# A change to a kernel

A Trainium2 kernel in raw Bass. Each change is traced through the code before it is run; then its result is given, and at the end why.

## The inputs

From the reference program:

~~~python
kernel_name = 'mk_gnn_ffn_d1_gnn_r8_fc1e0b'
~~~

The reference program's inputs, by name, type and shape:

~~~text
x: float32 [12500, 256]
src: int32 [200000]
dst: int32 [200000]
edge_weight: float32 [200000]
L0_gnn_c1_w1: float32 [256, 256]
L0_gnn_c1_b1: float32 [256]
L0_gnn_c1_w2: float32 [256, 256]
L0_gnn_c1_b2: float32 [256]
L0_gnn_c1_g: float32 [256]
L0_gnn_c1_b: float32 [256]
L0_gnn_bn1_g: float32 [256]
L0_gnn_bn1_b: float32 [256]
L0_gnn_c2_w1: float32 [256, 256]
L0_gnn_c2_b1: float32 [256]
L0_gnn_c2_w2: float32 [256, 256]
L0_gnn_c2_b2: float32 [256]
L0_gnn_c2_g: float32 [256]
L0_gnn_c2_b: float32 [256]
L0_gnn_bn2_g: float32 [256]
L0_gnn_bn2_b: float32 [256]
L0_ffn_Wr: float32 [256, 8]
L0_ffn_br: float32 [8]
L0_ffn_W1: float32 [8, 256, 256]
L0_ffn_b1: float32 [8, 256]
L0_ffn_g1: float32 [8, 256]
L0_ffn_be1: float32 [8, 256]
L0_ffn_m1: float32 [8, 256]
L0_ffn_v1: float32 [8, 256]
L0_ffn_W2: float32 [8, 256, 256]
L0_ffn_b2: float32 [8, 256]
L0_ffn_g2: float32 [8, 256]
L0_ffn_be2: float32 [8, 256]
L0_ffn_m2: float32 [8, 256]
L0_ffn_v2: float32 [8, 256]
L0_ffn_Wo: float32 [8, 256, 256]
L0_ffn_bo: float32 [8, 256]
~~~

## The kernel

This version passes the check below. Parts that the changes do not touch are left out, as marked.

~~~python
def build(nc, a, out):
    import math
    import concourse.bass as bass
    from concourse import mybir
    from contextlib import ExitStack
    fp32, f32r, i32 = mybir.dt.float32, mybir.dt.float32r, mybir.dt.int32
    ALU, ACT, AX = mybir.AluOpType, mybir.ActivationFunctionType, mybir.AxisListType
    P = 128
    N, C = a["x"].shape
    E = a["src"].shape[0]
    NX = a["L0_ffn_Wr"].shape[1]
    KC = C // P
    TPC = 4
    CH = TPC * P
    NCH = -(-N // CH)
    ET = -(-E // P)
    GT = 4
    GE = GT * P
    NG = -(-E // GE)
    GB = -(-NG // P)
    GW = GB * P
    TW = NG + NG % 2
    NB = -(-N // P)
# ... lines 24 to 29 left out
    USED = [[3, 2, 1, 0], [3, 2, 1, 0, 4]]
    RUNS = [(m, n, w, win) for w, runs in SHEETS for m, n, win in runs]
    SEGS, SHEET = [], []
# ... lines 33 to 40 left out
    SHEET_S = [sum(count for count, w in SHEET[:i]) for i in range(len(SHEET) + 1)]
    FGL = [SEG_G[SHEET_S[len(used)]] for used in USED]
    FG = FGL[1]
    FB = -(-FG // P)
    FR = [min(P, FG - b * P) for b in range(FB)]
    seg_of = [k for k, (n, w, win) in enumerate(SEGS) for _ in range(n)]
    SLOPE, FLOOR = 5, 15
# ... lines 48 to 73 left out
    def sem(name):
        return top.enter_context(nc.semaphore(name))
# ... lines 76 to 97 left out
    ZERO_Q = [q + 5 for q in HOT_Q]
# ... lines 99 to 113 left out
    with top:
        ident = sb(top, "ident", [P, P])
# ... lines 116 to 118 left out
        ones_row = sb(top, "ones_row", [1, P])
# ... lines 120 to 150 left out
        src_col = sb(edges, "src_col", [P, GT * TW], i32)
        rel_col = sb(edges, "rel_col", [P, GT * TW])
        ew_col = sb(edges, "ew_col", [P, GT * TW])
        base_row = sb(edges, "base_row", [1, GW], i32)
        lane = sb(edges, "lane", [P, P])
        far = sb(edges, "far", [1, 1], i32)
        seg_i = sb(edges, "seg_i", [1, len(SEGS)], i32)
        key_col = sb(edges, "key_col", [P, GT * FG])
        low_col = sb(edges, "low_col", [P, GT * FG])
# ... lines 160 to 165 left out
        def first_layer():
            with ExitStack() as s:
# ... lines 168 to 171 left out
                raw = {"src": in_agg(0, i32), "dst": in_agg(1, i32), "ew": in_agg(2)}
                src_f, dst_f = in_agg(3), in_agg(4)
                col_row, rel_row, past_row, key_row, high_row, low_row = (
                    agg[:, 1, i * FB * GE:(i + 1) * FB * GE].rearrange("p (b e) -> p b e", e=GE) for i in range(6))
                high_i = agg[:, 1, 6 * FB * GE:7 * FB * GE].bitcast(i32).rearrange("p (b e) -> p b e", e=GE)
# ... lines 177 to 180 left out
                past_c = sb(s, "past_c", [P, FB])
# ... lines 182 to 185 left out
                seg_row = sb(s, "seg_row", [1, FB * P])
                last_row, win_row = sb(s, "last_row", [1, FB * P]), sb(s, "win_row", [1, FB * P])
                seg_c, shift_c = sb(s, "seg_c", [P, 3 * FB]), sb(s, "shift_c", [P, FB])
                tile_min, window_f = sb(s, "tile_min", [P, FB * GT]), sb(s, "window_f", [P, FB * GT])
                window_i = sb(s, "window_i", [P, FB * GT], i32)
                group_min = sb(s, "group_min", [P, GB])
                group_max = sb(s, "group_max", [P, GB])
                span = sb(s, "span", [P, 1])
                limit = sb(s, "limit", [P, GB])
                base_i = sb(s, "base_i", [GB, P], i32)
                prow = [sb(s, f"prow{i}", [P, P]) for i in range(3)]
                brow = sb(s, "brow", [1, 2 * C])
                X = [sb(s, f"a_x{i}", [P, TPC, C]) for i in range(3)]
# ... lines 199 to 202 left out
                pT = [ps(s, f"a_pt{i}", [P, KC * CH]) for i in range(2)]
# ... lines 204 to 206 left out
                cent_a, cent_v = sem("a_cent_a"), sem("a_cent_v")
                turned, evac = sem("a_turned"), sem("a_evac")
                init, clear = sem("init"), sem("clear")
# ... lines 210 to 233 stand in the diff
                bounds = [(ready[c] + 1, (c + 1) * CH) for c in range(FRONT_C[0], NCH - 1) if ready[c] + 1 < NG]
                least_of_groups = [(FGL[0], bounds[0][0], 0)] + [
                    (lo, hi, node) for (lo, node), (hi, _) in zip(bounds, bounds[1:] + [(NG, N)]) if hi > lo]
                full_blocks, last_groups, last_edges = NG // P, E // GE - (NG // P) * P, E % GE
                n_index = 1 + bool(last_groups) + bool(last_edges)
                with nc.Block() as block:
                    @block.sync
                    def _(g):
                        def load(c):
# ... lines 243 to 245 left out
                            for j, k, r, d in rows(a["x"], c):
                                g.dma_start(X[c % 3][0:r, j:j + k, :], d).then_inc(rows_in[c % 3], 16)
# ... lines 248 to 261 left out
                    def _(g):
                        g.memset(ident[:, :], 0.0).then_inc(init, 1)
                        g.wait_ge(init, 1)
                        g.affine_select(out=ident[:, :], in_=ident[:, :], compare_op=ALU.not_equal, fill=1.0, base=0,
                                        pattern=[[-1, P]], channel_multiplier=1).then_inc(init, 1)
                        g.memset(eps_ln[:, :], LN_EPS).then_inc(init, 1)
                        g.memset(eps_ffn[:, :], FFN_EPS).then_inc(init, 1)
                        g.memset(wr_raw[:, :, :], 0.0).then_inc(init, 1)
                        g.memset(br_col[:, :], 0.0).then_inc(init, 1)
                        g.memset(ones_row[:, :], 1.0).then_inc(init, 1)
                        g.iota(lane[:, :], pattern=[[1, P]], base=0, channel_multiplier=0,
                               allow_small_or_imprecise_dtypes=True).then_inc(init, 1)
                        g.memset(one_col[:, :], 1.0).then_inc(init, 1)
                        g.memset(zero_col[:, :], 0.0).then_inc(init, 1)
# ... lines 276 to 284 left out
                        ins.then_inc(init, 1)
# ... lines 286 to 292 left out
                        g.wait_ge(clear, 3)
                        for n, dram, landed in (("src", a["src"], src_in), ("dst", a["dst"], dst_in),
                                                ("ew", a["edge_weight"], ew_in)):
                            lo = full_blocks * P * GE
                            g.dma_start(raw[n][:, 0:full_blocks, :],
                                        dram[0:lo].rearrange("(b p e) -> p b e", p=P, e=GE)).then_inc(landed, 16)
                            if last_groups:
                                g.dma_start(raw[n][0:last_groups, GB - 1, :],
                                            dram[lo:lo + last_groups * GE].rearrange("(p e) -> p e", e=GE)).then_inc(landed, 16)
                            if last_edges:
                                lo += last_groups * GE
                                g.dma_start(raw[n][last_groups:last_groups + 1, GB - 1, 0:last_edges],
                                            dram[lo:E].rearrange("(p e) -> p e", p=1)).then_inc(landed, 16)
                                if n == "dst":
                                    need = GE - last_edges
                                    g.dma_start(raw[n][last_groups:last_groups + 1, GB - 1, last_edges:GE],
                                                dram[E - need:E].rearrange("(p e) -> p e", p=1)).then_inc(landed, 16)
                        g.wait_ge(init, 6)
                        g.dma_start(bo_sb[:, :], a["L0_ffn_bo"]).then_inc(par_in, 16)
                        g.dma_start(br_col[0:NX, :], a["L0_ffn_br"].rearrange("(p n) -> p n", n=1)).then_inc(par_in, 16)
                        g.dma_start(wr_raw[:, :, 0:NX], a["L0_ffn_Wr"].rearrange("(k p) n -> p k n", p=P)).then_inc(par_in, 16)
                        for i, n in enumerate(conv_names):
                            g.dma_start(prow[2][KC * i:KC * (i + 1), :],
                                        a[n].rearrange("(m p) -> m p", p=P)).then_inc(par_in, 16)
                        for layer in range(2):
                            for i, n in enumerate(("g", "b", "be", "m", "v")):
# ... lines 319 to 324 stand in the diff
                        g.dma_start(w1[:, :, :], conv_weight("w1", 0)).then_inc(w1_in, 16)
                        for l in range(2):
                            g.dma_start(brow[0:1, l * C:(l + 1) * C],
                                        a[f"L0_gnn_c{l + 1}_b1"].rearrange("(p n) -> p n", p=1)).then_inc(bias_in, 16)
                        g.wait_ge(init, 4)
                        for i in range(NCH + 4):
                            c = i - 2
                            if 0 <= c < NCH:
                                g.wait_ge(turned, c + 1)
                                if c >= 2:
                                    g.wait_ge(prod, c - 1)
                                nn = nodes(c)
# ... lines 337 to 342 stand in the diff
                                if c >= 2:
                                    g.wait_ge(turned, c - 1)
                                for j, r in tiles(c)[0:TPC - 1]:
                                    ins = g.activation(Y[c % 2][0:r, j, :], X[c % 3][0:r, j, :], ACT.Identity,
# ... lines 347 to 356 left out
                            if c < NCH:
                                g.wait_ge(aggr, c + 1)
                                for j, k, r in groups(c):
                                    v = mv_of(c)[0:r, j:j + k, 1]
# ... lines 361 to 367 stand in the diff
                                g.wait_ge(idx, SEG)
# ... lines 369 to 392 stand in the diff
                            g.memset(raw[n][:, GB - 1, :], 0).then_inc(clear, 1)
                        for i in range(NCH + 4):
                            c = i - 1
                            if 0 <= c < NCH:
                                if c >= 2:
                                    g.wait_ge(turned, c - 1)
                                if len(tiles(c)) == TPC:
                                    j, r = tiles(c)[TPC - 1]
                                    g.tensor_scalar(Y[c % 2][0:r, j, :], X[c % 3][0:r, j, :], mv_of(c)[0:r, j, 0:1], None,
                                                    ALU.subtract).then_inc(cent_v, 1)
# ... lines 403 to 408 left out
                            if 0 <= c < NCH:
# ... lines 410 to 415 left out
                                for j, r in tiles(c):
                                    ins = g.scalar_tensor_tensor(
                                        H[c % 3][0:r, j, :], pH[c % 2][0:r, j, :], mv_of(c)[0:r, j, 1:2], b1_all[0][0:r, :],
                                        ALU.mult, ALU.add)
                                ins.then_inc(biased, 1)
                            c = i
                            if c < NCH:
                                g.wait_ge(rows_in[c % 3], dma_value(c, 3))
                                for j, r in tiles(c):
                                    ins = g.bn_stats(ST[c % 2][0:r, j, :], X[c % 3][0:r, j, :])
# ... lines 426 to 431 left out
                                for j, k, r in groups(c):
                                    ins = g.tensor_scalar(mv_of(c)[0:r, j:j + k, 2], mv_of(c)[0:r, j:j + k, 0], -1.0, None, ALU.mult)
                                ins.then_inc(minus, 1)
                            if i == 1:
                                flat = pH[1][:, :, :].rearrange("p j n -> p (j n)")
                                g.wait_ge(side_p, BIASES)
                                for l in range(2):
# ... lines 439 to 468 stand in the diff
                                                    flat[0:1, SEG_G[k]:SEG_G[k + m]].rearrange("o (m n) -> o m n", n=n), AX.X, ALU.min)
                                if FG < FB * P:
                                    g.tensor_copy(seg_row[:, FG:FB * P], flat[0:1, FG:FB * P])
                                g.tensor_copy(base_f[:, :], flat[0:GB, 0:P]).then_inc(idx, 1)
                                g.wait_ge(idx, GMIN)
                                for (m, n, w, win), k in zip(RUNS, RUN_S):
                                    g.tensor_copy(seg_row[:, SEG_G[k]:SEG_G[k + m]].rearrange("o (m n) -> o m n", n=n),
                                                  seg_min[:, k:k + m].unsqueeze(2).broadcast_to([1, m, n]))
                                g.tensor_copy(base_i[:, :], base_f[:, :])
# ... lines 478 to 530 stand in the diff
                                for layer in range(2):
                                    ins = g.tensor_reduce(least[:, 1 + layer:2 + layer], seg_min[:, 0:SHEET_S[len(USED[layer])]], AX.X, ALU.max)
                                ins.then_inc(late, 1)
                                g.wait_ge(late, 2)
                                g.tensor_tensor(under_row, least_row, base_r, ALU.subtract)
                                g.tensor_tensor(over_row, base_r, most_row, ALU.subtract)
                                for layer in range(2):
                                    v = least[:, 1 + layer:2 + layer]
                                    ins = g.tensor_scalar(v, v, float(W_SEG - FRONT_C[layer] * CH), None, ALU.add)
                                ins.then_inc(late, 1)
                                g.wait_ge(late, 3)
                                g.tensor_reduce(least[:, 0:1], under_row, AX.X, ALU.max)
                                g.tensor_reduce(least[:, 3:4], over_row, AX.X, ALU.max).then_inc(late, 1)
                                g.wait_ge(late, 4)
                                g.tensor_reduce(least[:, 4:5], least[:, 0:4], AX.X, ALU.max).then_inc(late, 1)
# ... lines 546 to 561 stand in the diff
                                    ins = g.tensor_copy(dst[:, :], pT[(i - 1) % 2][:, k * P:k * P + w])
                                ins.then_inc(par_v, 1)
                        g.wait_ge(base_ld, 16)
                        g.wait_ge(window_st, 16 * FB)
                        g.memset(base_i[0:1, 0:1], 0)
                    @block.tensor
                    def _(g):
                        g.wait_ge(init, 2)
                        for i in range(NCH + 4):
                            c = i - 2
                            if 0 <= c < NCH:
# ... lines 573 to 575 left out
                                if c >= 2:
                                    g.wait_ge(evac, c - 1)
                                if c + 1 == I_REL:
                                    g.wait_ge(idx, GMIN)
# ... lines 580 to 586 stand in the diff
                                    g.wait_ge(par_v, 1)
                                for j, r in tiles(c):
                                    for k in range(KC):
# ... lines 590 to 595 stand in the diff
                                if c == 0:
                                    g.wait_ge(w1_in, 16)
                                if c == 1:
# ... lines 599 to 606 left out
                            if i == 1:
                                flat = pH[1][:, :, :].rearrange("p j n -> p (j n)")
                                g.wait_ge(init, 7)
                                g.wait_ge(bias_in, 32)
# ... lines 611 to 662 stand in the diff
        F0 = [f * GT for f in FGL]
        NTL = [ET - f for f in F0]
        NQL = [NG - f for f in FGL]
# ... lines 666 to 672 left out
        far_sem = {n: sem(f"far_{n}") for n in ("idx", "gathered", "landed", "onehot", "sums", "added", "fixed", "split",
                                                "whole", "turned", "kept", "stored")}
# ... lines 675 to 691 left out
        def hot(layer, t):
            f, j = HOT_G[layer][t // GT], t % GT
            n, w, win = SEGS[seg_of[f]]
# ... lines 695 to 753 left out
        for layer in range(2):
            at = []
            for k in ADD_SEQ[layer]:
                i, j = SEG_AT[k]
                last = unit_at[layer][NB * (USED[layer].index(i) + 1) - 1]
# ... lines 759 to 766 left out
        for layer in range(2):
# ... lines 768 to 770 left out
            at, last = [], ZERO_Q[layer] + 3 - gap
            for c in seq:
                last = max(free[c], last + gap if last + gap < n_q - 4 else last)
# ... lines 774 to 789 left out
        def aggregate(layer):
            with ExitStack() as s:
# ... lines 792 to 840 left out
                def turns(g, start=None, window=None, tile=None, after=None, chunk=None):
# ... lines 842 to 857 left out
                with nc.Block() as block:
                    @block.sync
                    def _(g):
                        if layer == 0:
                            g.wait_ge(window_st, 16 * FB)
# ... lines 863 to 866 left out
                        def load(a):
# ... lines 868 to 870 left out
                            if hg == 0 and i in MADE[layer]:
                                last = made.index(SHEET_S[i + 1] - 1)
# ... lines 873 to 894 left out
                    def _(g):
                        def gather(t):
# ... lines 897 to 900 left out
                            g.indirect_dma_start(G[t % R], None, h_dram[layer], bass.IndirectOffsetOnAxis(
                                ap=src_col[:, col:col + 1], axis=0)).then_inc(ga[t % R], 16)
# ... lines 903 to 907 left out
                        def tile(q, j):
                            g.tensor_copy(far_idx[:, :], src_col[:, bass.ds(q + j * TW, 1)]).then_inc(far_sem["idx"], 1)
# ... lines 910 to 921 left out
                    def _(g):
                        def hot_products(t):
                            f, j, m, w, win = hot(layer, t)
# ... lines 925 to 1006 left out
                    def _(g):
                        def clear(m, part=0, parts=1):
# ... lines 1009 to 1046 left out
                        if layer == 0:
                            for k in range(KC):
                                g.activation(agg[:, k, 0:UPPER[0]], zero_col[:, :].broadcast_to([P, UPPER[0]]), ACT.Copy).then_inc(agg_set, 1)
# ... lines 1050 to 1110 left out
                    def _(g):
# ... lines 1112 to 1121 left out
                        def hot_rows(t):
                            f, j, m, w, win = hot(layer, t)
# ... lines 1124 to 1130 left out
                        def hot_add(t):
                            f, j, m, w, win = hot(layer, t)
# ... lines 1133 to 1150 left out
                        def seg_add(n):
# ... lines 1152 to 1159 left out
                            win = agg[:, :, bass.ds(base, w)]
# ... lines 1161 to 1201 left out
                        for q in range(NQ):
# ... lines 1203 to 1209 left out
                            win = agg[:, :, bass.ds(base, wide)]
# ... lines 1211 to 1249 left out
                        def tile(q, j):
# ... lines 1251 to 1256 left out
                            win = agg[:, :, bass.ds(base, P)]
# ... lines 1258 to 1968 left out
        def sb_right(name, shape, dt=fp32):
            return top.enter_context(nc.sbuf_tensor(name, shape, dt, side="right"))
# ... lines 1971 to 1997 left out
~~~

## The check

Each version is built for the chip and then run in the instruction-level simulator with its race detector on. The run must end, and the outputs must be finite and agree with the reference within bounds. A version can fail by a data race, a semaphore race, a deadlock, NaN or inf, wrong values, a read of memory that it has not written, or a refusal by the build. The simulator fills memory that was never written with NaN and refuses most reads of bytes that still belong to an earlier tile.

## Change 1, to the kernel above

~~~diff
--- before.py
+++ after.py
@@ -210,24 +210,23 @@
                 w1_in, bias_in, par_in = sem("w1_in"), sem("bias_in"), sem("par_in")
                 src_in, dst_in, ew_in = sem("src_in"), sem("dst_in"), sem("ew_in")
                 spread_v = sem("spread_v")
-                idx = sem("idx")
+                idx, edge, spans = sem("idx"), sem("edge"), sem("spans")
                 side_p = sem("side_p")
-                BIASES, MINS, SEG_COLS, SPANS, TURNS = 1, 2, 3, 4, 4
+                BIASES, MINS, SEG_COLS, TURNS = 1, 2, 3, 3
                 turn_a, par_v = sem("turn_a"), sem("par_v")
                 base_st, base_ld = sem("base_st"), sem("base_ld")
                 late = sem("late")
-                SRC, DST, MIN, MAX, HIGH_I, HIGH, LOW = range(1, 8)
-                REL = LOW + GB
-                GMIN = REL + 2
-                (SEG, SEGC, SHIFT, COL, WINDOW, WINDOW_I, TILE_REL, PAST, KEY_IN, PAST_C, KEY, WIDE, FAR_MAX, WIDE_MAX,
-                 SPAN) = range(GMIN + 1, GMIN + 16)
-                SPAN_ALL, FAR = SPAN + 1, SPAN + 3
+                (SRC, DST, HIGH_I, HIGH, LOW, REL, GMAX, SHIFT, COL, WINDOW, WINDOW_I, TILE_REL, PAST,
+                 KEY_IN, KEY, WIDE, FAR_MAX, WIDE_MAX) = range(1, 19)
+                MIN, TILE_MIN, MAX, GMIN, SEG, SEGC, PAST_C = range(1, 8)
+                SPAN, SPAN_ALL, FAR = 1, 2, 4
                 per = (KC * CH) // GE
                 turns = [(what, list(range(lo, min(lo + per, GB))))
                          for lo in range(0, GB, per) for what in ("src", "ew", "dst")] + [("front", [b]) for b in range(FB)]
                 NT = len(turns)
-                I_INDEX, I_REL, I_SEG, I_BASE, I_TURN = 5, 6, 7, 8, 9
-                I_PAR = I_TURN + NT
+                I_INDEX, I_REL, I_SEG, I_TURN = 5, 6, 7, 8
+                I_BASE, I_PAR = I_TURN + NT, I_TURN + NT + 1
+                SPANS = TURNS + NT + 1
                 assert I_PAR < NCH
                 def mv_of(c):
                     return ln1[:, c * TPC:(c + 1) * TPC, :]
@@ -319,6 +318,58 @@
                                 w = NX * KC
                                 g.dma_start(prow[layer][w * i:w * (i + 1), :],
                                             a[f"L0_ffn_{n}{layer + 1}"].rearrange("e (m p) -> (e m) p", p=P)).then_inc(par_in, 16)
+                        low, last, win = (seg_c[:, n * FB:(n + 1) * FB] for n in range(3))
+                        by_tile = [v.rearrange("p b (j e) -> p (b j) e", e=P) for v in (rel_row, col_row)]
+                        g.wait_ge(src_in, 16 * n_index)
+                        g.tensor_copy(src_f[:, :, :], raw["src"][:, :, :]).then_inc(edge, 1)
+                        g.wait_ge(dst_in, 16 * (n_index + bool(last_edges)))
+                        g.tensor_copy(dst_f[:, :, :], raw["dst"][:, :, :]).then_inc(edge, 1)
+                        g.tensor_single_scalar(high_i, raw["src"][:, 0:FB, :], P.bit_length() - 1,
+                                               ALU.arith_shift_right).then_inc(edge, 1)
+                        g.wait_ge(edge, HIGH_I)
+                        g.tensor_copy(high_row, high_i).then_inc(edge, 1)
+                        g.wait_ge(edge, HIGH)
+                        g.scalar_tensor_tensor(low_row, high_row, float(P), src_f[:, 0:FB, :], ALU.mult,
+                                               ALU.subtract).then_inc(edge, 1)
+                        g.wait_ge(idx, MAX)
+                        g.tensor_tensor(dst_f[:, :, :], dst_f[:, :, :], group_min[:, :].unsqueeze(2).broadcast_to([P, GB, GE]),
+                                        ALU.subtract).then_inc(edge, 1)
+                        g.tensor_tensor(group_max[:, :], group_max[:, :], group_min[:, :], ALU.subtract).then_inc(edge, 1)
+                        g.wait_ge(idx, SEGC)
+                        g.tensor_tensor(shift_c[:, :], group_min[:, 0:FB], low, ALU.subtract).then_inc(edge, 1)
+                        g.wait_ge(edge, SHIFT)
+                        g.tensor_tensor(col_row[:, :, :], dst_f[:, 0:FB, :], shift_c[:, :].unsqueeze(2).broadcast_to([P, FB, GE]),
+                                        ALU.add).then_inc(edge, 1)
+                        for b in range(FB):
+                            ins = g.tensor_scalar(window_f[:, b * GT:(b + 1) * GT], tile_min[:, b * GT:(b + 1) * GT],
+                                                  low[:, b:b + 1], last[:, b:b + 1], ALU.subtract, ALU.min)
+                        ins.then_inc(edge, 1)
+                        g.wait_ge(edge, WINDOW)
+                        g.tensor_copy(window_i[:, :], window_f[:, :]).then_inc(edge, 1)
+                        g.tensor_tensor(by_tile[0], by_tile[1], window_f[:, :].unsqueeze(2).broadcast_to([P, FB * GT, P]),
+                                        ALU.subtract).then_inc(edge, 1)
+                        g.wait_ge(edge, TILE_REL)
+                        for b in range(FB):
+                            ins = g.tensor_scalar(past_row[:, b, :], rel_row[:, b, :], win[:, b:b + 1], None, ALU.is_ge)
+                        ins.then_inc(edge, 1)
+                        for b in range(FB):
+                            ins = g.scalar_tensor_tensor(key_row[:, b, :], high_row[:, b, :], win[:, b:b + 1], rel_row[:, b, :],
+                                                         ALU.mult, ALU.add)
+                        ins.then_inc(edge, 1)
+                        g.wait_ge(edge, KEY_IN)
+                        g.scalar_tensor_tensor(key_row, past_row, -65536.0, key_row, ALU.mult, ALU.add).then_inc(edge, 1)
+                        g.wait_ge(edge, KEY)
+                        g.scalar_tensor_tensor(limit[:, :], group_max[:, :], float(SLOPE), limit[:, :], ALU.mult,
+                                               ALU.is_ge).then_inc(edge, 1)
+                        g.wait_ge(edge, WIDE)
+                        g.wait_ge(idx, PAST_C)
+                        for b, r in enumerate(FR):
+                            ins = g.scalar_tensor_tensor(group_max[0:r, b:b + 1], past_c[0:r, b:b + 1], float(P),
+                                                         group_max[0:r, b:b + 1], ALU.mult, ALU.max)
+                        ins.then_inc(edge, 1)
+                        g.wait_ge(edge, FAR_MAX)
+                        g.scalar_tensor_tensor(group_max[:, :], limit[:, :], float(P), group_max[:, :],
+                                               ALU.mult, ALU.max).then_inc(edge, 1)
                     N_PAR = 3 + len(conv_names) + 10
                     @block.scalar
                     def _(g):
@@ -337,6 +388,24 @@
                                 g.activation(YT[c % 2][:, :, 0:nn],
                                              pT[c % 2][:, :].rearrange("p (k n) -> p k n", k=KC)[:, :, 0:nn],
                                              ACT.Copy).then_inc(evac, 1)
+                            if I_TURN <= i < I_TURN + NT:
+                                what, bs = turns[i - I_TURN]
+                                dstbuf = {"src": src_col, "ew": ew_col, "dst": rel_col, "front": None}[what]
+                                g.wait_ge(side_p, TURNS + i - I_TURN + 1)
+                                if what == "front":
+                                    b, r = bs[0], FR[bs[0]]
+                                    for n, x in enumerate((key_col, low_col)):
+                                        ins = g.activation(
+                                            x[:, :].rearrange("p (j f) -> p j f", f=FG)[:, :, b * P:b * P + r],
+                                            pT[(i - 1) % 2][:, n * GE:(n + 1) * GE].rearrange("p (j f) -> p j f", f=P)[:, :, 0:r],
+                                            ACT.Copy)
+                                    bs = []
+                                for n, gb in enumerate(bs):
+                                    ins = g.activation(
+                                        dstbuf[:, :].rearrange("p (j q) -> p j q", q=TW)[:, :, gb * P:min((gb + 1) * P, TW)],
+                                        pT[(i - 1) % 2][:, n * GE:(n + 1) * GE].rearrange("p (j q) -> p j q", q=P)[
+                                            :, :, 0:min(P, TW - gb * P)], ACT.Copy)
+                                ins.then_inc(turn_a, 1)
                             c = i - 1
                             if 0 <= c < NCH:
                                 g.wait_ge(minus, c + 1)
@@ -361,7 +430,7 @@
                                     ins = g.activation(v, v, ACT.Sqrt, bias=eps_ln[0:r, :])
                                 ins.then_inc(sd, 1)
                             if i == I_BASE:
-                                g.wait_ge(idx, WINDOW_I)
+                                g.wait_ge(edge, WINDOW_I)
                                 for b, r in enumerate(FR):
                                     g.dma_start(window_dram[b * P:b * P + r, :], window_i[0:r, b * GT:(b + 1) * GT]).then_inc(window_st, 16)
                             if i == I_SEG:
@@ -369,24 +438,6 @@
                                 g.dma_start(base_dram, base_i[:, :]).then_inc(base_st, 16)
                                 g.wait_ge(base_st, 16)
                                 g.dma_start(base_row[:, :], base_dram.rearrange("(o b) p -> o (b p)", o=1)).then_inc(base_ld, 16)
-                            if I_TURN <= i < I_TURN + NT:
-                                what, bs = turns[i - I_TURN]
-                                dstbuf = {"src": src_col, "ew": ew_col, "dst": rel_col, "front": None}[what]
-                                g.wait_ge(side_p, TURNS + i - I_TURN + 1)
-                                if what == "front":
-                                    b, r = bs[0], FR[bs[0]]
-                                    for n, x in enumerate((key_col, low_col)):
-                                        ins = g.activation(
-                                            x[:, :].rearrange("p (j f) -> p j f", f=FG)[:, :, b * P:b * P + r],
-                                            pT[(i - 1) % 2][:, n * GE:(n + 1) * GE].rearrange("p (j f) -> p j f", f=P)[:, :, 0:r],
-                                            ACT.Copy)
-                                    bs = []
-                                for n, gb in enumerate(bs):
-                                    ins = g.activation(
-                                        dstbuf[:, :].rearrange("p (j q) -> p j q", q=TW)[:, :, gb * P:min((gb + 1) * P, TW)],
-                                        pT[(i - 1) % 2][:, n * GE:(n + 1) * GE].rearrange("p (j q) -> p j q", q=P)[
-                                            :, :, 0:min(P, TW - gb * P)], ACT.Copy)
-                                ins.then_inc(turn_a, 1)
                     @block.vector
                     def _(g):
                         for n in ("src", "dst", "ew"):
@@ -439,30 +490,19 @@
                                     ins = g.tensor_copy(b1_all[l][:, :], flat[:, l * C:(l + 1) * C])
                                 ins.then_inc(spread_v, 1)
                             if i == I_INDEX:
-                                g.wait_ge(clear, 3)
-                                g.wait_ge(src_in, 16 * n_index)
-                                g.tensor_copy(src_f[:, :, :], raw["src"][:, :, :]).then_inc(idx, 1)
-                                g.wait_ge(dst_in, 16 * (n_index + bool(last_edges)))
-                                g.tensor_copy(dst_f[:, :, :], raw["dst"][:, :, :]).then_inc(idx, 1)
-                                g.wait_ge(idx, DST)
+                                g.wait_ge(edge, DST)
                                 g.tensor_reduce(group_min[:, :], dst_f[:, :, :], AX.X, ALU.min).then_inc(idx, 1)
-                                g.tensor_reduce(group_max[:, :], dst_f[:, :, :], AX.X, ALU.max)
                                 g.tensor_reduce(tile_min[:, :], dst_f[:, 0:FB, :].rearrange("p b (j e) -> p (b j) e", e=P), AX.X,
-                                                ALU.min).then_inc(idx, 1)
-                                g.tensor_single_scalar(high_i, raw["src"][:, 0:FB, :], P.bit_length() - 1,
-                                                       ALU.arith_shift_right).then_inc(idx, 1)
-                                g.wait_ge(idx, HIGH_I)
-                                g.tensor_copy(high_row, high_i).then_inc(idx, 1)
-                                g.wait_ge(idx, HIGH)
-                                g.scalar_tensor_tensor(low_row, high_row, float(P), src_f[:, 0:FB, :], ALU.mult,
-                                                       ALU.subtract).then_inc(idx, 1)
+                                                ALU.min)
+                                g.tensor_reduce(group_max[:, :], dst_f[:, :, :], AX.X, ALU.max).then_inc(idx, 2)
+                            if i == I_TURN + NT // 2:
+                                g.wait_ge(edge, KEY_IN)
+                                g.tensor_reduce(past_c[:, :], past_row, AX.X, ALU.max).then_inc(idx, 1)
+                            if i == I_BASE - 1:
+                                g.wait_ge(edge, WIDE_MAX)
+                                g.tensor_reduce(span[:, :], group_max[:, :], AX.X, ALU.max).then_inc(spans, 1)
                             if i == I_REL:
                                 flat = pT[(i - 1) % 2]
-                                g.wait_ge(idx, MAX)
-                                for e in range(GB):
-                                    g.tensor_scalar(dst_f[:, e, :], dst_f[:, e, :], group_min[:, e:e + 1], None,
-                                                    ALU.subtract).then_inc(idx, 1)
-                                g.tensor_tensor(group_max[:, :], group_max[:, :], group_min[:, :], ALU.subtract).then_inc(idx, 1)
                                 g.wait_ge(side_p, MINS)
                                 for (m, n, w, win), k in zip(RUNS, RUN_S):
                                     g.tensor_reduce(seg_min[:, k:k + m],
@@ -478,53 +518,12 @@
                                 g.tensor_copy(seg_i[:, :], seg_min[:, :]).then_inc(idx, 1)
                             if i == I_SEG:
                                 flat = pT[(i - 1) % 2]
-                                low, last, win = (seg_c[:, n * FB:(n + 1) * FB] for n in range(3))
-                                by_tile = [v.rearrange("p b (j e) -> p (b j) e", e=P) for v in (rel_row, col_row)]
                                 g.wait_ge(side_p, SEG_COLS)
                                 g.tensor_copy(seg_c[:, :], flat[:, 0:3 * FB]).then_inc(idx, 1)
-                                g.wait_ge(idx, SEGC)
-                                g.tensor_tensor(shift_c[:, :], group_min[:, 0:FB], low, ALU.subtract).then_inc(idx, 1)
-                                g.wait_ge(idx, SHIFT)
-                                for b in range(FB):
-                                    ins = g.tensor_scalar(col_row[:, b, :], dst_f[:, b, :], shift_c[:, b:b + 1], None, ALU.add)
-                                ins.then_inc(idx, 1)
-                                for b in range(FB):
-                                    ins = g.tensor_scalar(window_f[:, b * GT:(b + 1) * GT], tile_min[:, b * GT:(b + 1) * GT],
-                                                          low[:, b:b + 1], last[:, b:b + 1], ALU.subtract, ALU.min)
-                                ins.then_inc(idx, 1)
-                                g.wait_ge(idx, WINDOW)
-                                g.tensor_copy(window_i[:, :], window_f[:, :]).then_inc(idx, 1)
-                                g.tensor_tensor(by_tile[0], by_tile[1], window_f[:, :].unsqueeze(2).broadcast_to([P, FB * GT, P]),
-                                                ALU.subtract).then_inc(idx, 1)
-                                g.wait_ge(idx, TILE_REL)
-                                for b in range(FB):
-                                    ins = g.tensor_scalar(past_row[:, b, :], rel_row[:, b, :], win[:, b:b + 1], None, ALU.is_ge)
-                                ins.then_inc(idx, 1)
-                                for b in range(FB):
-                                    ins = g.scalar_tensor_tensor(key_row[:, b, :], high_row[:, b, :], win[:, b:b + 1], rel_row[:, b, :],
-                                                                 ALU.mult, ALU.add)
-                                ins.then_inc(idx, 1)
-                                g.wait_ge(idx, KEY_IN)
-                                g.tensor_reduce(past_c[:, :], past_row, AX.X, ALU.max).then_inc(idx, 1)
-                                g.scalar_tensor_tensor(key_row, past_row, -65536.0, key_row, ALU.mult, ALU.add).then_inc(idx, 1)
-                                g.wait_ge(idx, KEY)
-                                g.wait_ge(init, 11)
-                                g.scalar_tensor_tensor(limit[:, :], group_max[:, :], float(SLOPE), limit[:, :], ALU.mult,
-                                                       ALU.is_ge).then_inc(idx, 1)
-                                g.wait_ge(idx, WIDE)
-                                for b, r in enumerate(FR):
-                                    ins = g.scalar_tensor_tensor(group_max[0:r, b:b + 1], past_c[0:r, b:b + 1], float(P),
-                                                                 group_max[0:r, b:b + 1], ALU.mult, ALU.max)
-                                ins.then_inc(idx, 1)
-                                g.wait_ge(idx, FAR_MAX)
-                                g.scalar_tensor_tensor(group_max[:, :], limit[:, :], float(P), group_max[:, :],
-                                                       ALU.mult, ALU.max).then_inc(idx, 1)
-                                g.wait_ge(idx, WIDE_MAX)
-                                g.tensor_reduce(span[:, :], group_max[:, :], AX.X, ALU.max).then_inc(idx, 1)
                             if i == I_BASE:
                                 flat = pT[(i - 1) % 2]
                                 g.wait_ge(side_p, SPANS)
-                                g.tensor_reduce(span[0:1, :], flat[0:1, 0:P], AX.X, ALU.max).then_inc(idx, 1)
+                                g.tensor_reduce(span[0:1, :], flat[0:1, 0:P], AX.X, ALU.max).then_inc(spans, 1)
                                 g.wait_ge(late, 1)
                                 g.wait_ge(base_ld, 16)
                                 g.tensor_copy(base_r, base_row[:, :])
@@ -546,16 +545,16 @@
                                 g.wait_ge(late, 5)
                                 g.tensor_scalar(least[:, 5:6], least[:, 4:5], 0.0, float(P), ALU.is_gt, ALU.mult).then_inc(late, 1)
                                 g.wait_ge(late, 6)
-                                g.wait_ge(idx, SPAN_ALL)
+                                g.wait_ge(spans, SPAN_ALL)
                                 g.tensor_tensor(span[0:1, :], span[0:1, :], least[:, 5:6], ALU.max).then_inc(late, 1)
                                 g.wait_ge(late, 7)
                                 g.tensor_scalar(least[:, 6:7], span[0:1, :], float(P), float(P), ALU.is_ge, ALU.mult).then_inc(late, 1)
                                 g.wait_ge(late, 8)
                                 g.tensor_tensor(span[0:1, :], span[0:1, :], least[:, 6:7], ALU.add).then_inc(late, 1)
                                 g.wait_ge(late, 9)
-                                g.tensor_copy(far[:, :], span[0:1, :]).then_inc(idx, 1)
-                                g.wait_ge(idx, SPAN_ALL + 1)
-                                g.tensor_single_scalar(far[:, :], far[:, :], P.bit_length() - 1, ALU.arith_shift_right).then_inc(idx, 1)
+                                g.tensor_copy(far[:, :], span[0:1, :]).then_inc(spans, 1)
+                                g.wait_ge(spans, SPAN_ALL + 1)
+                                g.tensor_single_scalar(far[:, :], far[:, :], P.bit_length() - 1, ALU.arith_shift_right).then_inc(spans, 1)
                             if i == I_PAR:
                                 g.wait_ge(side_p, TURNS + NT + 1)
                                 for k, (dst, w) in enumerate(((ffn_p[0], 5 * NX * KC), (ffn_p[1], 5 * NX * KC), (conv_p, 10 * KC))):
@@ -580,7 +579,7 @@
                                 if c + 1 == I_SEG:
                                     g.wait_ge(idx, SEGC)
                                 if c + 1 == I_BASE:
-                                    g.wait_ge(idx, SPAN_ALL)
+                                    g.wait_ge(spans, SPAN_ALL)
                                 if I_TURN <= c + 1 < I_TURN + NT:
                                     g.wait_ge(turn_a, c + 1 - I_TURN + 1)
                                 if c + 1 == I_PAR:
@@ -590,6 +589,51 @@
                                         ins = g.transpose(pT[b][:, k * CH + j * P:k * CH + j * P + r],
                                                           Y[b][0:r, j, k * P:(k + 1) * P], ident[0:r, 0:r])
                                 ins.then_inc(turned, 1)
+                            side = pT[(i - 1) % 2]
+                            if i == I_REL:
+                                g.wait_ge(evac, i - 2)
+                                g.wait_ge(idx, MIN)
+                                for b in range(1, FB):
+                                    g.transpose(side[0:1, b * P:(b + 1) * P], group_min[:, b:b + 1], ident[:, :])
+                                g.transpose(side[0:GB, 0:P], group_min[:, :], ident[:, :]).then_inc(side_p, 1)
+                            if i == I_SEG:
+                                g.wait_ge(evac, i - 2)
+                                g.wait_ge(idx, SEG)
+                                g.wait_ge(init, 11)
+                                for n, row in enumerate((seg_row, last_row, win_row)):
+                                    for b in range(FB):
+                                        ins = g.matmul(side[:, n * FB + b:n * FB + b + 1], row[:, b * P:(b + 1) * P], ones_row[:, 0:1],
+                                                       start=True, stop=True)
+                                ins.then_inc(side_p, 1)
+                            if i == I_BASE:
+                                g.wait_ge(evac, i - 2)
+                                g.wait_ge(spans, SPAN)
+                                g.transpose(side[0:1, 0:P], span[:, :], ident[:, :]).then_inc(side_p, 1)
+                            if I_TURN <= i < I_TURN + NT:
+                                what, bs = turns[i - I_TURN]
+                                srcbuf = {"src": src_f, "ew": raw["ew"], "dst": dst_f, "front": None}[what]
+                                g.wait_ge(evac, i - 2)
+                                if what == "ew":
+                                    g.wait_ge(ew_in, 16 * n_index)
+                                g.wait_ge(edge, KEY if what == "front" else REL)
+                                if what == "front":
+                                    b, r = bs[0], FR[bs[0]]
+                                    for n, row in enumerate((key_row, low_row)):
+                                        for j in range(GT):
+                                            ins = g.transpose(side[:, (n * GT + j) * P:(n * GT + j) * P + r],
+                                                              row[0:r, b, j * P:(j + 1) * P], ident[0:r, 0:r])
+                                    bs = []
+                                for n, gb in enumerate(bs):
+                                    for j in range(GT):
+                                        ins = g.transpose(side[:, (n * GT + j) * P:(n * GT + j + 1) * P],
+                                                          srcbuf[:, gb, j * P:(j + 1) * P], ident[:, :])
+                                ins.then_inc(side_p, 1)
+                            if i == I_PAR:
+                                g.wait_ge(evac, i - 2)
+                                g.wait_ge(par_in, 16 * N_PAR)
+                                for k, w in enumerate((5 * NX * KC, 5 * NX * KC, 10 * KC)):
+                                    ins = g.transpose(side[:, k * P:k * P + w], prow[k][0:w, :], ident[0:w, 0:w])
+                                ins.then_inc(side_p, 1)
                             c = i - 3
                             if 0 <= c < NCH:
                                 g.wait_ge(evac, c + 1)
@@ -611,52 +655,6 @@
                                 for l in range(2):
                                     ins = g.matmul(flat[:, l * C:(l + 1) * C], ones_row[:, :], brow[0:1, l * C:(l + 1) * C],
                                                    start=True, stop=True)
-                                ins.then_inc(side_p, 1)
-                            side = pT[(i - 1) % 2]
-                            if i == I_REL:
-                                g.wait_ge(evac, i - 2)
-                                g.wait_ge(idx, MIN)
-                                for b in range(1, FB):
-                                    g.transpose(side[0:1, b * P:(b + 1) * P], group_min[:, b:b + 1], ident[:, :])
-                                g.transpose(side[0:GB, 0:P], group_min[:, :], ident[:, :]).then_inc(side_p, 1)
-                            if i == I_SEG:
-                                g.wait_ge(evac, i - 2)
-                                g.wait_ge(idx, SEG)
-                                g.wait_ge(init, 11)
-                                for n, row in enumerate((seg_row, last_row, win_row)):
-                                    for b in range(FB):
-                                        ins = g.matmul(side[:, n * FB + b:n * FB + b + 1], row[:, b * P:(b + 1) * P], ones_row[:, 0:1],
-                                                       start=True, stop=True)
-                                ins.then_inc(side_p, 1)
-                            if i == I_BASE:
-                                g.wait_ge(evac, i - 2)
-                                g.wait_ge(idx, SPAN)
-                                g.transpose(side[0:1, 0:P], span[:, :], ident[:, :]).then_inc(side_p, 1)
-                            if I_TURN <= i < I_TURN + NT:
-                                what, bs = turns[i - I_TURN]
-                                srcbuf = {"src": src_f, "ew": raw["ew"], "dst": dst_f, "front": None}[what]
-                                g.wait_ge(evac, i - 2)
-                                if what == "ew":
-                                    g.wait_ge(ew_in, 16 * n_index)
-                                if what == "front":
-                                    g.wait_ge(idx, KEY)
-                                if what == "front":
-                                    b, r = bs[0], FR[bs[0]]
-                                    for n, row in enumerate((key_row, low_row)):
-                                        for j in range(GT):
-                                            ins = g.transpose(side[:, (n * GT + j) * P:(n * GT + j) * P + r],
-                                                              row[0:r, b, j * P:(j + 1) * P], ident[0:r, 0:r])
-                                    bs = []
-                                for n, gb in enumerate(bs):
-                                    for j in range(GT):
-                                        ins = g.transpose(side[:, (n * GT + j) * P:(n * GT + j + 1) * P],
-                                                          srcbuf[:, gb, j * P:(j + 1) * P], ident[:, :])
-                                ins.then_inc(side_p, 1)
-                            if i == I_PAR:
-                                g.wait_ge(evac, i - 2)
-                                g.wait_ge(par_in, 16 * N_PAR)
-                                for k, w in enumerate((5 * NX * KC, 5 * NX * KC, 10 * KC)):
-                                    ins = g.transpose(side[:, k * P:k * P + w], prow[k][0:w, :], ident[0:w, 0:w])
                                 ins.then_inc(side_p, 1)
         R, RO = 16, 12
         RG, ROG, AG = R // GT, RO // GT, 2
~~~

### Trace

1. Hunks in order.
 - Semaphores: `edge` and `spans` are added beside `idx`, most of the constants are renumbered, and `TURNS` goes from 4 to 3. I_TURN becomes 8, I_BASE becomes 8+NT, I_PAR becomes 9+NT, and `SPANS = TURNS + NT + 1`.
 - GpSimd: a new chain over src_f, dst_f, high_i, high_row, low_row, group_max, shift_c, col_row, window_f, window_i, rel_row, past_row, key_row and limit, signalling `edge`.
 - Scalar: the turn evacuation (pT to src_col, ew_col, rel_col, key_col, low_col; `turn_a`) moves before the c = i-1 part. The window store waits on `edge`.
 - Vector: I_INDEX keeps only the three reduces, with `then_inc(idx, 2)` on the last. past_c is reduced at I_TURN + NT//2, span at I_BASE-1. I_REL and I_SEG are thinned, and I_BASE uses `spans`.
 - Tensor: the I_BASE guard waits on `spans`. The `side` blocks move ahead of the c = i-3 products, and the turn blocks wait on `edge`.

2. Count of `edge`. The names in range(1, 19) number 18. The increments in order are src_f 1, dst_f 2, high_i 3, high_row 4, low_row 5, dst_f minus min 6, group_max minus min 7, shift_c 8, col_row 9, window_f 10, window_i 11, rel_row 12, past_row 13, key_row 14, key_row 15, limit 16, group_max 17 and group_max 18. They match the names, and only GpSimd increments the semaphore, so no foreign increment can meet a wait.

3. Count of `idx`. group_min gives 1, group_max adds 2 for 3 = MAX, base_f gives 4 = GMIN, seg_i 5 = SEG, seg_c 6 = SEGC, past_c 7 = PAST_C. Is `then_inc(idx, 2)` legal on a compute instruction? The Trainium skill's overview says compute semaphores increment by 1, but no printed message shows a refusal of 2. This stays a small risk of a refusal. The tile_min reduce carries no increment, but it stands before the group_max reduce on a strict FIFO engine, and that later increment covers it.

4. Count of `spans`. span gives 1, the row reduce 2 = SPAN_ALL, the far copy 3, the shift 4 = FAR. `g.wait_ge(spans, SPAN_ALL + 1)` is met by the copy. These counts agree.

5. Do the GpSimd reads have their inputs? `g.wait_ge(clear, 3)` stands earlier on the same queue, before the loads, so dropping Vector's copy of that wait loses nothing for raw. src_f follows src_in; dst_f follows dst_in with its extra transfer. col_row reads dst_f after SHIFT = 8, which is past REL = 6. by_tile reads col_row after WINDOW = 10, past COL = 9. `limit` is read after waits on this engine's own later work (KEY = 15). Its initial write is in lines left out; if it belongs to the printed init sequence it precedes those increments. All operands are in SBUF, so GpSimd is allowed them.

6. Could the new cross waits form a cycle? Vector at i = 5 waits `edge` >= 2, which needs only DMAs. GpSimd then waits idx 3 from that trip. At i = 6 PE waits idx MIN and gives side_p 2; Vector reaches 4 and 5. At i = 7 PE waits SEG and gives side_p 3; Vector gives SEGC = 6, which releases GpSimd to KEY. past_c needs `edge` 14, which precedes GpSimd's own wait for PAST_C. Vector at I_BASE-1 = 7+NT waits WIDE_MAX, after past_c at 8 + NT//2 or in the same trip's textual order. There is no cycle here.

7. Scalar at turn i now waits side_p before its c = i-1 work. PE's side block at i needs the c = i-2 transposes, whose Y was centred in trip i-1, and evac i-2, done in scalar trip i-1. PE no longer runs products before it. `edge` REL or KEY comes from step 6. No block is found.

8. PSUM reuse. At trip i PE writes main tiles to pT[i % 2] and side data to pT[(i-1) % 2]. That buffer last held chunk i-3, and evac >= i-2 covers it. The next writer, chunk i-1 in trip i+1, waits through `if c + 1 == I_BASE: g.wait_ge(spans, SPAN_ALL)` or its siblings. The writes are protected; the reads depend on side_p.

9. Count of `side_p`, in PE's new program order. Biases at i = 1 give 1. MINS at 6 gives 2. SEG_COLS at 7 gives 3. Turns at 8 .. 7+NT give 4 .. 3+NT; the scalar wait `TURNS + i - I_TURN + 1` is 4 at the first turn and 3+NT at the last, correct. I_BASE gives 4+NT = SPANS, correct. I_PAR gives 5+NT.

10. What does Vector wait for at I_PAR? The unchanged line is `g.wait_ge(side_p, TURNS + NT + 1)`. Formerly TURNS was 4 and SPANS was 4 too, so the value was 5+NT and matched the PAR transposes. Now TURNS is 3, so the value is 4+NT, equal to SPANS. For an NT of 4, the wait asks for 8 while the PAR transposes signal 9. Vector already met 8 in the previous trip at I_BASE, so the wait orders nothing new.

11. What is then unordered? PE writes `side[:, k * P:k * P + w]` in pT[(I_PAR-1) % 2] from prow, after evac and `par_in`. Vector reads `pT[(i - 1) % 2][:, k * P:k * P + w]` into ffn_p and conv_p. Could another Vector wait cover it? The c = i-1 part waits `turned` >= i-2, signalled by PE in trip i-1, before the PAR block. The bias part's wait is in left-out lines. The loop length NCH + 4 and PE's products at c = i-3 point to bias at c = i-4, needing products of PE trip i-1, again before the PAR block. Only a bias stage at i-3 would wait for products that now follow the side block in the same trip. The wait for span data reaches only trip I_BASE.

12. Consequence. Vector can read the bank while PE writes it, or while it still holds chunk I_PAR-3's transposed rows. The PSUM page says a TensorE write and a VectorE read of one bank and quadrant at once is a collision. No Vector wait traced above orders the pair, and nobody waits for side_p 5+NT. `par_v` orders only the following overwrite. If the schedule lets the read go early, ffn_p and conv_p would also hold wrong parameters.

13. Remaining places. The window store waits `edge` WINDOW_I = 11, correct. `g.wait_ge(edge, KEY if what == "front" else REL)` covers src_f (1) and dst_f (6); the front turns' low_row (5) lies under KEY. The I_REL base-row work no longer touches dst_f.

14. Weighing. The side_p off-by-one at I_PAR is ranked first: it leaves a PE write and a Vector read of PSUM unordered, and the race detector should report it before any value comparison. The increment of 2 and an unseen bias-stage wait that happens to order the pair are the lesser possibilities. Forecast: a data race on pT at I_PAR.

Verdict before the run: it fails with a data race (chance of passing: 10 in 100).

### Result

The version was refused by the build.

~~~text
AssertionError: tensor_scalar on nc.gpsimd: op0=arith_shift_right and op1=bypass must each be one of bypass, add, subtract, mult, max, min, is_equal, is_gt, is_ge, is_le, is_lt, the Pool engine's TENSOR_SCALAR op set (neuron-cc: NCC_IXCG966 "Instruction engine check failed (Pool)"; a bit-vector op pair is a Vector-engine-only form there, NCC_IBIR766). not_equal and the bit-vector ops run on nc.vector.tensor_scalar; divide, pow, mod and abs_max on neither engine's tensor_scalar
  line 1993, in kernel: build(nc, aps, out)
  line 1962, in build: first_layer()
  line 260, in first_layer: @block.gpsimd
  line 327, in _: g.tensor_single_scalar(high_i, raw["src"][:, 0:FB, :], P.bit_length() - 1,
~~~

## Trying a fix

The refusal names line 327: `g.tensor_single_scalar(high_i, ...)` on nc.gpsimd has op0=arith_shift_right, outside Pool's TENSOR_SCALAR set. The change moved this shift from Vector to GpSimd. The other printed tensor_scalar ops moved there use subtract, min and is_ge, all listed. The shift must return to Vector and still supply `edge` increment 3. After Vector's wait for `edge` DST = 2 both source loads are ordered before it, its increment cannot satisfy that wait early, and GpSimd's wait for HIGH_I = 3 keeps the rest of the chain in count. Separately, steps 9 to 11 hold: at I_PAR Vector waits for TURNS + NT + 1 = 4+NT, while the PAR transposes signal 5+NT. That wait needs TURNS + NT + 2.

~~~diff
--- before.py
+++ after.py
@@ -325,6 +325,4 @@
                         g.wait_ge(dst_in, 16 * (n_index + bool(last_edges)))
                         g.tensor_copy(dst_f[:, :, :], raw["dst"][:, :, :]).then_inc(edge, 1)
-                        g.tensor_single_scalar(high_i, raw["src"][:, 0:FB, :], P.bit_length() - 1,
-                                               ALU.arith_shift_right).then_inc(edge, 1)
                         g.wait_ge(edge, HIGH_I)
                         g.tensor_copy(high_row, high_i).then_inc(edge, 1)
@@ -492,4 +490,6 @@
                             if i == I_INDEX:
                                 g.wait_ge(edge, DST)
+                                g.tensor_single_scalar(high_i, raw["src"][:, 0:FB, :], P.bit_length() - 1,
+                                                       ALU.arith_shift_right).then_inc(edge, 1)
                                 g.tensor_reduce(group_min[:, :], dst_f[:, :, :], AX.X, ALU.min).then_inc(idx, 1)
                                 g.tensor_reduce(tile_min[:, :], dst_f[:, 0:FB, :].rearrange("p b (j e) -> p (b j) e", e=P), AX.X,
@@ -557,5 +557,5 @@
                                 g.tensor_single_scalar(far[:, :], far[:, :], P.bit_length() - 1, ALU.arith_shift_right).then_inc(spans, 1)
                             if i == I_PAR:
-                                g.wait_ge(side_p, TURNS + NT + 1)
+                                g.wait_ge(side_p, TURNS + NT + 2)
                                 for k, (dst, w) in enumerate(((ffn_p[0], 5 * NX * KC), (ffn_p[1], 5 * NX * KC), (conv_p, 10 * KC))):
                                     ins = g.tensor_copy(dst[:, :], pT[(i - 1) % 2][:, k * P:k * P + w])
~~~

The shift becomes a Vector instruction again, and `edge` still counts 18 with HIGH_I third. GpSimd's new wait on Vector closes no cycle, because Vector at I_INDEX needs only the two copies already issued. The I_PAR wait now equals the PAR signal. The main remaining risk is another refusal hidden behind this one, such as `scalar_tensor_tensor` on GpSimd; a race in left-out lines is smaller. A pass is somewhat more likely than not. Chance of passing: 62 in 100.

The patched version was refused by the build.

~~~text
ValueError: I-293: Engine Pool is invalid for TensorScalarPtr instruction. Must be DVE. A scalar_tensor_tensor runs only on the Vector engine (DVE), and the compiler refuses the program. Use nc.vector.scalar_tensor_tensor
  line 1993, in kernel: build(nc, aps, out)
  line 1962, in build: first_layer()
  line 260, in first_layer: @block.gpsimd
  line 330, in _: g.scalar_tensor_tensor(low_row, high_row, float(P), src_f[:, 0:FB, :], ALU.mult,
~~~

### A second try, on top of the first

The first try cleared its fault: the shift passed, and a second one that it hid now shows. Line 330 is the `low_row` `scalar_tensor_tensor` on nc.gpsimd, a TensorScalarPtr form that the message allows on the Vector engine only. The change put six call sites of it on GpSimd: `low_row`, two for `key_row`, `limit` and two for `group_max`. The three bulk rows can stay on GpSimd as a `tensor_scalar` followed by a `tensor_tensor`, with an `edge` wait between. That adds LOW_IN, KEY_HIGH and KEY_PAST, so range(1, 19) becomes range(1, 22). `high_row` has its last reader before KEY_IN and can hold the product with -65536. The three small column steps go to Vector directly before `span`, after a wait for KEY, with their increments kept. `tensor_tensor` with comparison or max is then not needed on GpSimd.

~~~diff
--- before.py
+++ after.py
@@ -217,6 +217,6 @@
                 base_st, base_ld = sem("base_st"), sem("base_ld")
                 late = sem("late")
-                (SRC, DST, HIGH_I, HIGH, LOW, REL, GMAX, SHIFT, COL, WINDOW, WINDOW_I, TILE_REL, PAST,
-                 KEY_IN, KEY, WIDE, FAR_MAX, WIDE_MAX) = range(1, 19)
+                (SRC, DST, HIGH_I, HIGH, LOW_IN, LOW, REL, GMAX, SHIFT, COL, WINDOW, WINDOW_I, TILE_REL, PAST,
+                 KEY_HIGH, KEY_IN, KEY_PAST, KEY, WIDE, FAR_MAX, WIDE_MAX) = range(1, 22)
                 MIN, TILE_MIN, MAX, GMIN, SEG, SEGC, PAST_C = range(1, 8)
                 SPAN, SPAN_ALL, FAR = 1, 2, 4
@@ -328,6 +328,7 @@
                         g.tensor_copy(high_row, high_i).then_inc(edge, 1)
                         g.wait_ge(edge, HIGH)
-                        g.scalar_tensor_tensor(low_row, high_row, float(P), src_f[:, 0:FB, :], ALU.mult,
-                                               ALU.subtract).then_inc(edge, 1)
+                        g.tensor_scalar(low_row, high_row, float(P), None, ALU.mult).then_inc(edge, 1)
+                        g.wait_ge(edge, LOW_IN)
+                        g.tensor_tensor(low_row, low_row, src_f[:, 0:FB, :], ALU.subtract).then_inc(edge, 1)
                         g.wait_ge(idx, MAX)
                         g.tensor_tensor(dst_f[:, :, :], dst_f[:, :, :], group_min[:, :].unsqueeze(2).broadcast_to([P, GB, GE]),
@@ -352,21 +353,12 @@
                         ins.then_inc(edge, 1)
                         for b in range(FB):
-                            ins = g.scalar_tensor_tensor(key_row[:, b, :], high_row[:, b, :], win[:, b:b + 1], rel_row[:, b, :],
-                                                         ALU.mult, ALU.add)
+                            ins = g.tensor_scalar(key_row[:, b, :], high_row[:, b, :], win[:, b:b + 1], None, ALU.mult)
                         ins.then_inc(edge, 1)
+                        g.wait_ge(edge, KEY_HIGH)
+                        g.tensor_tensor(key_row, key_row, rel_row[:, :, :], ALU.add).then_inc(edge, 1)
                         g.wait_ge(edge, KEY_IN)
-                        g.scalar_tensor_tensor(key_row, past_row, -65536.0, key_row, ALU.mult, ALU.add).then_inc(edge, 1)
-                        g.wait_ge(edge, KEY)
-                        g.scalar_tensor_tensor(limit[:, :], group_max[:, :], float(SLOPE), limit[:, :], ALU.mult,
-                                               ALU.is_ge).then_inc(edge, 1)
-                        g.wait_ge(edge, WIDE)
-                        g.wait_ge(idx, PAST_C)
-                        for b, r in enumerate(FR):
-                            ins = g.scalar_tensor_tensor(group_max[0:r, b:b + 1], past_c[0:r, b:b + 1], float(P),
-                                                         group_max[0:r, b:b + 1], ALU.mult, ALU.max)
-                        ins.then_inc(edge, 1)
-                        g.wait_ge(edge, FAR_MAX)
-                        g.scalar_tensor_tensor(group_max[:, :], limit[:, :], float(P), group_max[:, :],
-                                               ALU.mult, ALU.max).then_inc(edge, 1)
+                        g.tensor_scalar(high_row, past_row, -65536.0, None, ALU.mult).then_inc(edge, 1)
+                        g.wait_ge(edge, KEY_PAST)
+                        g.tensor_tensor(key_row, key_row, high_row, ALU.add).then_inc(edge, 1)
                     N_PAR = 3 + len(conv_names) + 10
                     @block.scalar
@@ -500,4 +492,16 @@
                                 g.tensor_reduce(past_c[:, :], past_row, AX.X, ALU.max).then_inc(idx, 1)
                             if i == I_BASE - 1:
+                                g.wait_ge(edge, KEY)
+                                g.scalar_tensor_tensor(limit[:, :], group_max[:, :], float(SLOPE), limit[:, :], ALU.mult,
+                                                       ALU.is_ge).then_inc(edge, 1)
+                                g.wait_ge(edge, WIDE)
+                                g.wait_ge(idx, PAST_C)
+                                for b, r in enumerate(FR):
+                                    ins = g.scalar_tensor_tensor(group_max[0:r, b:b + 1], past_c[0:r, b:b + 1], float(P),
+                                                                 group_max[0:r, b:b + 1], ALU.mult, ALU.max)
+                                ins.then_inc(edge, 1)
+                                g.wait_ge(edge, FAR_MAX)
+                                g.scalar_tensor_tensor(group_max[:, :], limit[:, :], float(P), group_max[:, :],
+                                                       ALU.mult, ALU.max).then_inc(edge, 1)
                                 g.wait_ge(edge, WIDE_MAX)
                                 g.tensor_reduce(span[:, :], group_max[:, :], AX.X, ALU.max).then_inc(spans, 1)
~~~

No printed `scalar_tensor_tensor` remains on GpSimd. `edge` now has 21 names and 21 increments, each dependent step waits for its producer, and Vector's late steps follow KEY, after which GpSimd adds none. The products and sums keep the same values for integers of this size. Risks are another limit of GpSimd on the remaining forms, and a race that the two refusals hid in left-out lines. A pass is more likely than not. Chance of passing: 66 in 100.

The patched version passed the check.

The pass confirms that the shift and the rewritten steps build and run in the simulator; the patched version was not run on a chip. The second try says that the shift had already passed, but the second refusal came while the GpSimd block was being built, before the Vector block that then held the shift. Only this last run shows that the shift is accepted there. The patch cures the fault for the check. It gives up part of the move: the shift and three column steps run on Vector again, so Vector now waits for KEY and does those steps in trip I_BASE - 1. The new I_PAR wait follows from the count but was not tested alone.

## Why change 1 failed

The deciding rule comes from the first message: the Pool engine's TENSOR_SCALAR op set holds no shift or bit-vector op. No semaphore or order of events is involved. Before the change the same instruction ran on Vector, which the rule allows.

The second message gives a further rule that the first refusal hid: a `scalar_tensor_tensor` runs only on the Vector engine, whatever ALU operations it carries. The calls for `low_row`, `key_row`, `limit` and `group_max` also stood on Vector before the change. Such a step can go back to Vector, or, where its ops allow it, stay on GpSimd as a `tensor_scalar` and a `tensor_tensor` with a wait between them; the patch that passed does both.

On a chip. The build refuses this version, so no program exists and nothing reaches a chip.

The trace in hindsight. Step 5 went wrong. It closed the moved GpSimd chain with "All operands are in SBUF, so GpSimd is allowed them", which tests the memory and neither the operation nor the instruction form. Step 2 counted `high_i` as increment 3 but never asked whether that engine can shift. The printed diff shows `ALU.arith_shift_right` and the `scalar_tensor_tensor` calls leaving the Vector block and entering the GpSimd block, so each needed its own check against the new engine.

Step 3 looked for a refusal only in `then_inc(idx, 2)`. The patched version keeps that increment and passed, so the check accepts it.

The forecast race of steps 10 to 12 has sound arithmetic. With `TURNS` at 3, the wait `TURNS + NT + 1` is 4 + NT, while the I_PAR transposes bring `side_p` to 5 + NT. The patched version waits for `TURNS + NT + 2`. No run built with the old wait, so whether the race would have been reported is not known. It could in any case come only after a build, so ranking it first was the second error.

To carry over. When instructions move from Vector to GpSimd, check each one's form and ALU operation against what the Pool engine takes, as well as its operands' memory. Shifts and other bit-vector ops in tensor_scalar are refused there, and so is every `scalar_tensor_tensor`. Such a refusal comes before any race that the simulator could find, and the first refusal can hide the next.
